# A change to a kernel

A Trainium2 kernel in raw Bass. Each change is traced through the code before it is run; then its result is given, and at the end why.

## The inputs

The reference program's inputs, by name, type and shape:

~~~text
x: float32 [64, 32, 256]
ctx_1024: float32 [64, 257, 256]
L0_xattn_Wq: float32 [256, 256]
L0_xattn_bq: float32 [256]
L0_xattn_Wk: float32 [256, 256]
L0_xattn_bk: float32 [256]
L0_xattn_Wv: float32 [256, 256]
L0_xattn_bv: float32 [256]
L0_xattn_Wo: float32 [256, 256]
L0_xattn_bo: float32 [256]
L0_attn_W_attn: float32 [768, 256]
L0_attn_b_attn: float32 [768]
L0_attn_W_proj: float32 [256, 256]
L0_attn_b_proj: float32 [256]
L0_ffn_router_w: float32 [8, 256]
L0_ffn_router_b: float32 [8]
L0_ffn_expert_w: float32 [8, 256, 256]
L0_ffn_expert_b: float32 [8, 256]
~~~

## The kernel

This version passes the check below. Parts that the changes do not touch are left out, as marked.

~~~python
from contextlib import ExitStack
import concourse.bass as bass
from concourse import mybir
F32 = mybir.dt.float32
BF16 = mybir.dt.bfloat16
I32 = mybir.dt.int32
ALU = mybir.AluOpType
ACT = mybir.ActivationFunctionType
AX = mybir.AxisListType
P = 128
B, LQ, D = 64, 32, 256
LK = 257
# ... lines 13 to 16 left out
G = 4
NG = B // G
T = 4
ROWS = G * T
W = LK + 1
SCALE = 0.25
EPS = 1e-5
SHIFT = 8.0
ROUND = 1.5 * 2.0 ** 23
TOL = 2e-5
GUESS = (-0.0292, -0.0017, -0.1859, 0.264)
ACT_ROWS = (range(4), range(4, 7), range(7, 10))
DVE_ROWS = range(10, 16)
JUNK = 4
SLOW_STEPS = 40
class Tile:
# ... lines 33 to 35 left out
    def plus(self, d):
        return Tile(self.i, self.c + d, self.per)
    def from_two(self):
        return not (isinstance(self.n, int) and self.c < 2)
def normalise(nc, block, x_sb, ident, x_nt, sbuf, psum, sem):
    stats = sbuf("ln_stats", [P, NG, 6])
    mv = sbuf("ln_mv", [P, NG, 2])
    var, inv, root = sbuf("ln_var", [P, NG]), sbuf("ln_inv", [P, NG]), sbuf("ln_root", [P, NG])
# ... lines 44 to 48 left out
    def vector(dve):
        v = nc.vector
        for g in range(NG):
            ins = v.bn_stats(stats[:, g, :], x_sb[:, g, :])
# ... lines 53 to 60 left out
        v.reciprocal(inv[:, :], var[:, :]).then_inc(inv_made, 1)
        dve.wait_ge(root_made, 1)
        dve.wait_ge(inv_made, 1)
        v.tensor_tensor(inv[:, :], root[:, :], root[:, :], ALU.mult).then_inc(dve_ln, 1)
        dve.wait_ge(dve_ln, 4)
        v.tensor_tensor(inv[:, :], inv[:, :], var[:, :], ALU.mult).then_inc(dve_ln, 1)
        dve.wait_ge(dve_ln, 5)
        v.tensor_scalar(inv[:, :], inv[:, :], -0.5, 1.5, ALU.mult, ALU.add).then_inc(dve_ln, 1)
        dve.wait_ge(dve_ln, 6)
        v.tensor_tensor(root[:, :], root[:, :], inv[:, :], ALU.mult).then_inc(dve_ln, 1)
        dve.wait_ge(dve_ln, 7)
        for g in range(NG):
            if g >= 2:
                dve.wait_ge(turned, g - 1)
            v.tensor_scalar(x_n[:, g % 2, :], x_sb[:, g, :], mv[:, g, 0:1], root[:, g:g + 1], ALU.subtract, ALU.mult
                            ).then_inc(normed, 1)
    def scalar(act):
        act.wait_ge(inv_made, 1)
        nc.scalar.activation(root[:, :], inv[:, :], ACT.Sqrt).then_inc(root_made, 1)
# ... lines 80 to 83 left out
    def tensor(pe):
        for g in range(NG):
# ... lines 86 to 88 left out
            for c in range(NC):
                mm = nc.tensor.transpose(turned_ps[:, g % 2, c * P:(c + 1) * P], x_n[:, g % 2, c * P:(c + 1) * P], ident[:, :])
            mm.then_inc(turned, 1)
    return vector, scalar, tensor, kept
def queries(nc, a, x_sb, ident, quad_mask, wk, wv, wo, bk, q_t, vl_dram, row):
    with ExitStack() as ctx:
        sb = lambda name, shape, dt=F32: ctx.enter_context(nc.sbuf_tensor(name, shape, dt))
        sem = lambda name: ctx.enter_context(nc.semaphore(name))
# ... lines 97 to 102 left out
        last = sb("last", [P, NC, B])
# ... lines 104 to 112 left out
        with nc.Block() as block:
            ln_vector, ln_scalar, ln_tensor, ln_kept = normalise(nc, block, x_sb, ident, x_nt, sb, ps, sem)
            @block.sync
            def _(sp):
                sp.dma_start(x_sb[:, :, :], a["x"]).then_inc(x_in, 16)
                sp.dma_start(ident[:, :], a["ident"]).then_inc(c_in, 16)
                sp.dma_start(quad_mask[:, :], a["quad_mask"]).then_inc(c_in, 16)
                for t, name in ((wq, "wq"), (wk, "wk"), (wv, "wv"), (wo, "wo"), (bq, "bq"), (bk, "bk"), (bv, "bv"),
                                (bo, "bo"), (last, "ctx_last")):
                    sp.dma_start(t[:], a[name]).then_inc(w_in, 16)
                sp.wait_ge(widened, 1)
                sp.dma_start(vl_dram, vl_wide[:, :, :]).then_inc(vl_out, 16)
# ... lines 125 to 131 left out
            def _(dve):
# ... lines 133 to 136 left out
                for c in range(NC):
                    ins = nc.vector.tensor_copy(bv_b[:, c, :], bv[:, c:c + 1].to_broadcast([P, P]))
# ... lines 139 to 147 left out
                nc.vector.tensor_tensor(x_sb[:, :, :], x_sb[:, :, :], row[:, :].unsqueeze(1).to_broadcast([P, NG, D]),
# ... lines 149 to 151 left out
            def _(act):
                ln_scalar(act)
                act.wait_ge(prepared, 4)
                for k in range(8):
                    act.wait_ge(q_made, k + 1)
                    m, n = k % 2, k // 2
                    nc.scalar.activation(q_t[:, m, n * 512:(n + 1) * 512], q_ps[:, k % 2, :], ACT.Identity,
                                         bias=bq_s[:, m:m + 1], scale=SCALE).then_inc(q_kept, 1)
            @block.tensor
            def _(pe):
# ... lines 162 to 164 left out
                for c in range(NC):
                    mm = nc.tensor.matmul(last_ps[:, 0:D], last[:, c, :], wv[:, c, :], start=(c == 0), stop=(c == NC - 1))
                mm.then_inc(last_made, 1)
                pe.wait_ge(prepared, 4)
                for c in range(NC):
                    nc.tensor.matmul(row_ps[:, 0:D], bv_b[:, c, :], wo[:, c, :], start=(c == 0), stop=False)
# ... lines 171 to 175 left out
                        pe.wait_ge(q_kept, k - 1)
                    for c in range(NC):
                        mm = nc.tensor.matmul(q_ps[:, k % 2, :], wq[:, c, m * P:(m + 1) * P], x_nt[:, c, n * 512:(n + 1) * 512],
                                              start=(c == 0), stop=(c == NC - 1))
                    mm.then_inc(q_made, 1)
def build(nc, a, out):
    with ExitStack() as kernel_ctx:
        keep = lambda name, shape, dt=F32: kernel_ctx.enter_context(nc.sbuf_tensor(name, shape, dt))
# ... lines 184 to 194 stand in the diff
        wk = sb("wk", [P, NC, D])
        wv = sb("wv", [P, NC, D])
        wo = sb("wo", [P, NC, D])
        bk = sb("bk", [P, NC])
        q_t = sb("q_t", [P, NC, B * LQ])
# ... lines 200 to 209 stand in the diff
        ctx_sb = sb("ctx_sb", [P, 2, G, NC, LK])
        k_t = sb("k_t", [P, 2, NC, W])
        q_bd = sb("q_bd", [P, 2, NC, P])
        v_sb = sb("v_sb", [P, 4, G, 2, D])
        s_sb = sb("s_sb", [P, 4, G, T, W])
        sh_sb = sb("sh_sb", [P, 2, G, T, W])
        a_t = sb("a_t", [P, 2, 2, T * P])
        al_t = sb("al_t", [T, 2, P])
        vl = sb("vl", [T, 2, G, D])
        om = sb("om", [P, 2, NC, T, LQ])
        pair_sum = sb("pair_sum", [P, NC, 2, LQ])
        o_sb = sb("o_sb", [P, 2, NC * P])
        y_sb = sb("y_sb", [P, D])
# ... lines 223 to 229 stand in the diff
        top_sum, above, per_mean, lin = small("top_sum"), small("above"), small("per_mean"), small("lin")
        tau = small("tau")
        low = small("low")
        total, ratio, inv = small("total"), small("ratio"), small("inv")
        count = small("count")
        step_ = small("step_")
        neg4, inv4 = small("neg4", 2), small("inv4", 2)
        f4, d4 = small("f4"), small("d4")
        neg5 = small("neg5", 2)
        weight_sum = small("weight_sum", 2)
        off = small("off")
# ... lines 241 to 247 left out
        vl_in = [sem("vl_in0"), sem("vl_in1")]
        k_made, k_kept = sem("k_made"), sem("k_kept")
        v_made, v_kept = sem("v_made"), sem("v_kept")
        s_made, s_kept, sh_kept = sem("s_made"), sem("s_kept"), sem("sh_kept")
        bd_made = sem("bd_made")
        tau4_made, f4_made, tau5_made = sem("tau4_made"), sem("f4_made"), sem("tau5_made")
        weights_made, a_turned, a_kept = sem("weights_made"), sem("a_turned"), sem("a_kept")
        o_made, o_copied, o_masked = sem("o_made"), sem("o_copied"), sem("o_masked")
# ... lines 256 to 263 stand in the diff
                peeled(c)
            with e.Fori(0, (NG - 4) // 4) as i:
                for c in range(3, 7):
                    step(Tile(i, c), True, True, True, True, True)
            for c in range(NG - 1, NG + 3):
                peeled(c)
        with nc.Block() as block:
            @block.sync
            def _(sp):
# ... lines 273 to 275 left out
                def load_vl(g):
                    with nc.allow_non_contiguous_dma(reason="one row of 1 KiB for each quad"):
                        sp.dma_start(vl[:, g.c % 2], vl_dram[bass.ds(g.n * G, G)].rearrange("b t n -> t b n")
# ... lines 279 to 298 left out
            def _(pool):
                def block_diagonal(n, par, first):
                    if not first:
                        pool.wait_ge(s_made, n * 2 - 2)
                    qv = q_t[:, :, bass.ds(n * LQ, LQ)].unsqueeze(2).to_broadcast([P, NC, T, LQ])
                    mv = quad_mask[:, :].unsqueeze(1).unsqueeze(3).to_broadcast([P, NC, T, LQ])
                    nc.gpsimd.tensor_tensor(q_bd[:, par].rearrange("p c (j q) -> p c j q", j=T), qv, mv,
                                            ALU.mult).then_inc(bd_made, 1)
                def gather_output(g, b):
                    n = g.n * G + b
                    pool.wait_ge(o_copied, n + 1)
                    mv = quad_mask[:, :].unsqueeze(1).unsqueeze(3).to_broadcast([P, NC, T, LQ])
# ... lines 311 to 314 left out
                                            ALU.add).then_inc(o_paired, 1)
                    pool.wait_ge(o_paired, n + 1)
                    if b == 0 and not (g.c < 2 and isinstance(g.n, int)):
                        pool.wait_ge(y_made, g.n - 1)
                    nc.gpsimd.tensor_tensor(o_t[:, g.c % 2, :, b * LQ:(b + 1) * LQ], pair_sum[:, :, 0, :], pair_sum[:, :, 1, :],
                                            ALU.add).then_inc(o_kept, 1)
                    pool.wait_ge(o_kept, n + 1)
                def residual(g):
# ... lines 323 to 330 stand in the diff
                        if outputs:
# ... lines 332 to 337 stand in the diff
                def keys(g, b):
                    n = g.n * G + b
                    if b == 0:
                        pe.wait_ge(ctx_in[g.c % 2], (g.half + 1) * 16)
                    for m in range(NC):
                        if not (g.c == 0 and b == 0):
                            pe.wait_ge(k_kept, n * 2 + (m - 1))
                        for c in range(NC):
                            mm = nc.tensor.matmul(k_ps[:, m, 0:LK], wk[:, c, m * P:(m + 1) * P],
                                                  ctx_sb[:, g.c % 2, b, c, :], start=(c == 0), stop=(c == NC - 1))
                        mm.then_inc(k_made, 1)
                def values(g, b):
# ... lines 350 to 352 left out
                    for j in range(2):
                        for c in range(NC):
                            mm = nc.tensor.matmul(v_ps[:, j * D:(j + 1) * D], ctx_sb[:, g.c % 2, b, c, j * P:(j + 1) * P],
                                                  wv[:, c, :], start=(c == 0), stop=(c == NC - 1))
# ... lines 357 to 368 left out
                def turn(g, b):
                    n = g.n * G + b
                    pe.wait_ge(weights_made, n + 1)
# ... lines 372 to 376 left out
                    for t in range(T):
                        for j in range(2):
                            nc.tensor.transpose(t_ps[:, (j * T + t) * P:(j * T + t + 1) * P],
                                                s_sb[:, g.c % 4, b, t, j * P:(j + 1) * P], ident[:, :])
                    nc.tensor.transpose(o_ps[0:T, D:D + P], s_sb[:, g.c % 4, b, :, LM], ident[:, :]
# ... lines 382 to 398 left out
                def project(g, outputs):
                    pe.wait_ge(o_kept, g.n * G + G)
                    pe.wait_ge(o_copied, g.n * G + G)
                    if outputs:
                        pe.wait_ge(a_kept, g.n * G + G + 1)
                    for c in range(NC):
                        mm = nc.tensor.matmul(o_ps[:, D:2 * D], o_t[:, g.c % 2, c, :], wo[:, c, :],
                                              start=(c == 0), stop=(c == NC - 1))
                    mm.then_inc(y_made, 1)
                def step(k, loads, search, refines, outputs, projects):
                    nxt, old = k.plus(1), k.plus(-2)
                    for b in range(G):
                        if loads:
                            keys(nxt, b)
                        if b and loads:
                            scores(nxt, b - 1, 1)
                        if b == 0 and search:
                            scores(k, G - 1, 1)
                        if outputs:
                            turn(old, b)
                        if loads:
                            values(nxt, b)
                        if b == 0 and projects:
                            project(k.plus(-3), outputs)
                        if outputs:
                            output(old, b)
                        if loads:
                            scores(nxt, b, 0)
                steps(pe, step)
            @block.scalar
            def _(act):
                def keep_keys(g, b):
                    n = g.n * G + b
                    for m in range(NC):
# ... lines 433 to 435 left out
                        nc.scalar.activation(k_t[:, b % 2, m, 0:LK], k_ps[:, m, 0:LK], ACT.Identity, bias=bk[:, m:m + 1],
                                             accum_out=k_t[:, b % 2, m, LK:W]).then_inc(k_kept, 1)
# ... lines 438 to 450 left out
                def keep_projected(g, outputs):
                    act.wait_ge(y_made, g.n + 1)
                    if outputs:
# ... lines 454 to 457 left out
                def keep_scores(g, b, pair):
                    n = g.n * G + b
                    act.wait_ge(s_made, n * 2 + (pair + 1))
                    if b == 0 and pair == 0 and g.from_two():
                        act.wait_ge(tau4_made, g.n - 1)
                    nc.scalar.activation(s_sb[:, g.c % 4, b, 2 * pair:2 * pair + 2, :], s_ps[:, :, 0:W], ACT.Copy
                                         ).then_inc(s_kept, 1)
                    nc.scalar.activation(sh_sb[:, g.c % 2, b, 2 * pair:2 * pair + 2, :], s_ps[:, :, 0:W], ACT.Copy,
                                         bias=SHIFT).then_inc(sh_kept, 1)
                len_act = DVE_ROWS[0]
                def exact_excess(g, rows):
                    for r in rows:
                        if r == 0:
                            act.wait_ge(tau4_made, g.n + 1)
                        if r >= JUNK:
                            act.wait_ge(f4_made, g.n * len_act + (r - JUNK + 1))
                        nc.scalar.activation(junk_a[:, r % JUNK, :], s_sb[:, g.c % 4, r // T, r % T, 0:LK], ACT.Relu,
                                             bias=neg4[:, g.c % 2, r:r + 1], accum_out=f4[:, 0, r:r + 1]).then_inc(f4_made, 1)
                def weights(g, b):
                    if b == 0:
                        act.wait_ge(tau5_made, g.n + 1)
                    for t in range(T):
                        row, r = s_sb[:, g.c % 4, b, t, 0:LK], b * T + t
                        ins = nc.scalar.activation(row, row, ACT.Relu, bias=neg5[:, g.c % 2, r:r + 1],
                                                   accum_out=weight_sum[:, g.c % 2, r:r + 1])
                    ins.then_inc(weights_made, 1)
# ... lines 484 to 491 left out
                def step(k, loads, search, refines, outputs, projects):
                    nxt, last, old = k.plus(1), k.plus(-1), k.plus(-2)
                    for b in range(G):
                        if loads:
                            keep_keys(nxt, b)
                        if b and loads:
                            keep_scores(nxt, b - 1, 1)
                        if b == 0 and search:
                            keep_scores(k, G - 1, 1)
                        if outputs:
                            keep_turned(old, b)
                            if b < G - 1:
                                weights(old, b + 1)
                            keep_output(old, b)
                        if b == 0 and projects:
                            keep_projected(k.plus(-3), outputs)
                        if loads:
                            keep_scores(nxt, b, 0)
                            keep_values(nxt, b)
                        if refines and b < 3:
                            exact_excess(last, ACT_ROWS[b])
                        if refines and b == G - 1:
                            weights(last, 0)
                steps(act, step)
            @block.vector
            def _(dve):
                class Chain:
                    def __init__(self, semaphore, per):
                        self.sem, self.per = semaphore, per
                    def start(self, g):
                        self.g, self.n = g, 0
                    def __call__(self, ins, meanwhile=None):
                        self.n += 1
                        ins.then_inc(self.sem, 1)
                        if meanwhile:
                            meanwhile()
                        dve.wait_ge(self.sem, self.g.n * self.per + self.n)
                    def post(self, ins):
                        self.n += 1
                        ins.then_inc(self.sem, 1)
                    def settle(self, open_=0):
# ... lines 533 to 539 stand in the diff
                        if r % T == 0:
                            dve.wait_ge(s_kept, (g.n * G + r // T) * 2 + 2)
                            dve.sem_inc(dve_waited, 1)
                        ins = v.max(top[:, r, :], s_sb[:, g.c % 4, r // T, r % T, 0:LK])
                        if r == ROWS - 1:
                            ins.then_inc(top_made, 1)
# ... lines 546 to 561 stand in the diff
                    for r in range(ROWS):
                        row = sh_sb[:, g.c % 2, r // T, r % T, 0:LK]
                        if r >= JUNK:
                            newton.settle(JUNK - 1)
                        newton.post(v.scalar_tensor_tensor(junk_v[:, r % JUNK, :], row, t[:, 0, r:r + 1], row, ALU.is_gt,
                                                           ALU.mult, accum_out=total[:, 0, r:r + 1]))
                    newton.settle()
                def newton_round(t, fast, inverse, meanwhile):
                    other = lambda j: lambda: meanwhile(j)
                    newton(v.reciprocal(inv[:, 0, :], t[:, 0, :]), other(0))
                    newton(v.tensor_tensor(ratio[:, 0, :], total[:, 0, :], inv[:, 0, :], ALU.mult), other(1))
                    newton(v.tensor_scalar(count[:, 0, :], ratio[:, 0, :], -0.45, ROUND, ALU.add, ALU.add), other(2))
# ... lines 574 to 608 stand in the diff
                        largest(k, range(3 * T, ROWS))
                        dve.wait_ge(top_made, k.n + 1)
                        first_guess(k)
                        newton.start(k)
                        dve.wait_ge(sh_kept, (k.n + 1) * (2 * G))
                        newton(v.tensor_tensor(tau[:, 0, :], tau[:, 0, :], low[:, 0, :], ALU.max))
                        sums_above(k, tau)
                        newton_round(tau, True, inv[:, 0, :], lambda j: exact_excess(last, DVE_ROWS[j:j + 1]) if refines else None)
                        sums_above(k, tau)
                        newton_round(tau, True, inv[:, 0, :], lambda j: largest(nxt, (j,)) if loads and j < T else None)
                        sums_above(k, low)
                    else:
                        if refines:
# ... lines 622 to 653 stand in the diff
                dve.wait_ge(flag_made, 1)
                nc.vector.tensor_copy(flag[:, :], least_all[:, :]).then_inc(flag_made, 1)
                dve.wait_ge(flag_made, 2)
            @block.tensor
            def _(pe):
                pe.wait_ge(least_made, 1)
                nc.tensor.transpose(turned[0:1, 0:P], least[:, :], ident[:, :]).then_inc(flag_turned, 1)
                pe.wait_ge(flag_turned, 1)
def general_cross_attention(nc, a, x_sb, ident, quad_mask, flag, wk, wv, wo, bk, q_t, vl_dram, row):
    with ExitStack() as ctx:
        sb = lambda name, shape, dt=F32: ctx.enter_context(nc.sbuf_tensor(name, shape, dt))
        sem = lambda name: ctx.enter_context(nc.semaphore(name))
        ps = lambda name, shape: ctx.enter_context(nc.psum_tensor(name, shape, F32))
        ctx_sb = sb("g_ctx", [P, G, NC, LK])
        vl = sb("g_vl", [T, G, D])
        k_t = sb("g_k", [P, NC, LK])
        q_bd = sb("g_bd", [P, NC, P])
        v_sb = sb("g_v", [P, 2, D])
        s_sb = sb("g_s", [P, T, LK])
        zeros = sb("g_zeros", [P, LK])
        junk = sb("g_junk", [P, 2, T, LK])
        low, excess, count, inv, neg = (sb(f"g_{n}", [P, T]) for n in ("low", "excess", "count", "inv", "neg"))
# ... lines 676 to 688 left out
        v_made, v_kept, newton, stepped, w_made, turned, a_kept = (sem(f"g_{n}") for n in (
            "v_made", "v_kept", "newton", "stepped", "w_made", "turned", "a_kept"))
        o_made, o_masked, o_kept, y_made, y_kept = (sem(f"g_{n}") for n in ("o_made", "o_masked", "o_kept", "y_made", "y_kept"))
        START, EACH = 3, 4
        with nc.Block() as block:
            def needed(e):
                return e.If(e.value_load(flag[0:1, 0:1], min_val=0, max_val=1) < 1)
            @block.sync
            def _(sp):
                with needed(sp):
                    sp.dma_start(x_sb[:, :, :], a["x"]).then_inc(row_in, 16)
                    with sp.Fori(0, NG) as g:
# ... lines 701 to 704 left out
                        with nc.allow_non_contiguous_dma(reason="one row of 1 KiB for each quad"):
                            sp.dma_start(vl[:, :, :], vl_dram[bass.ds(g * G, G)].rearrange("b t n -> t b n")
# ... lines 707 to 709 left out
            def _(pool):
                with needed(pool):
                    with pool.Fori(0, B) as n:
                        pool.wait_ge(s_made, n)
                        qv = q_t[:, :, bass.ds(n * LQ, LQ)].unsqueeze(2).to_broadcast([P, NC, T, LQ])
                        mv = quad_mask[:, :].unsqueeze(1).unsqueeze(3).to_broadcast([P, NC, T, LQ])
# ... lines 716 to 719 left out
            def _(pe):
                with needed(pe):
                    with pe.Fori(0, NG) as g:
                        pe.wait_ge(loaded, g * 16 + 16)
                        pe.wait_ge(vl_loaded, g * 16 + 16)
                        for b in range(G):
                            n = g * G + b
                            pe.wait_ge(v_kept, n)
                            for m in range(NC):
                                for c in range(NC):
                                    mm = nc.tensor.matmul(kv_ps[:, m, 0:LK], wk[:, c, m * P:(m + 1) * P], ctx_sb[:, b, c, :],
# ... lines 731 to 735 left out
                            for t in range(T):
                                h = slice(64 * (t % 2), 64 * (t % 2) + 64)
                                mm = nc.tensor.matmul(s_ps[:, t, 0:LK], q_bd[h, t // 2, :], k_t[h, t // 2, :],
                                                      start=True, stop=True)
                            mm.then_inc(s_made, 1)
                            for j in range(2):
                                for c in range(NC):
                                    mm = nc.tensor.matmul(kv_ps[:, j, 0:D], ctx_sb[:, b, c, j * P:(j + 1) * P], wv[:, c, :],
# ... lines 744 to 748 left out
                            for t in range(T):
                                for j in range(2):
                                    nc.tensor.transpose(t_ps[:, j, t * P:(t + 1) * P], s_sb[:, t, j * P:(j + 1) * P], ident[:, :])
                            nc.tensor.transpose(o_ps[0:T, D:D + P], s_sb[:, :, LM], ident[:, :]).then_inc(turned, 1)
# ... lines 753 to 766 left out
                        for c in range(NC):
                            mm = nc.tensor.matmul(y_ps[:, 0:D], o_t[:, c, :], wo[:, c, :], start=(c == 0), stop=(c == NC - 1))
# ... lines 769 to 771 left out
            def _(act):
                with needed(act):
                    with act.Fori(0, B) as n:
                        act.wait_ge(k_made, n + 1)
                        for m in range(NC):
                            ins = nc.scalar.activation(k_t[:, m, :], kv_ps[:, m, 0:LK], ACT.Identity, bias=bk[:, m:m + 1])
                        ins.then_inc(k_kept, 1)
                        act.wait_ge(s_made, n + 1)
                        nc.scalar.activation(s_sb[:, :, :], s_ps[:, :, 0:LK], ACT.Copy).then_inc(s_kept, 1)
# ... lines 781 to 787 left out
            def _(dve):
                v = nc.vector
                with needed(dve):
# ... lines 791 to 793 left out
                    v.tensor_tensor(x_sb[:, :, :], x_sb[:, :, :], row[:, :].unsqueeze(1).to_broadcast([P, NG, D]), ALU.add
                                    ).then_inc(row_added, 1)
                    dve.wait_ge(row_added, 1)
                    with dve.Fori(0, NG) as g:
                        for b in range(G):
# ... lines 799 to 801 left out
                            v.tensor_reduce(low[:, :], s_sb[:, :, :], AX.X, ALU.max).then_inc(newton, 1)
                            dve.wait_ge(newton, done + 1)
                            v.tensor_scalar(low[:, :], low[:, :], -1.0, None, ALU.add).then_inc(newton, 1)
                            dve.wait_ge(newton, done + 2)
                            dve.sem_inc(dve_waited, 1)
                            with dve.Fori(0, SLOW_STEPS) as k:
                                at = done + k * EACH + 2
                                for t in range(T):
                                    v.scalar_tensor_tensor(junk[:, 0, t, :], s_sb[:, t, :], low[:, t:t + 1], zeros[:, :],
                                                           ALU.subtract, ALU.max, accum_out=excess[:, t:t + 1])
                                    ins = v.tensor_scalar(junk[:, 1, t, :], s_sb[:, t, :], low[:, t:t + 1], None, ALU.is_gt,
                                                          ALU.add, accum_out=count[:, t:t + 1])
                                ins.then_inc(newton, 1)
                                dve.wait_ge(newton, at + 1)
                                v.tensor_scalar(count[:, :], count[:, :], 1.0, None, ALU.max).then_inc(newton, 1)
                                dve.wait_ge(newton, at + 2)
                                v.reciprocal(inv[:, :], count[:, :]).then_inc(newton, 1)
                                dve.wait_ge(newton, at + 3)
                                v.scalar_tensor_tensor(inv[:, :], excess[:, :], -1.0, inv[:, :], ALU.add, ALU.mult
                                                       ).then_inc(newton, 1)
                                dve.wait_ge(newton, at + 4)
                                v.scalar_tensor_tensor(low[:, :], inv[:, :], 0.0, low[:, :], ALU.max, ALU.add
                                                       ).then_inc(stepped, 1)
                                dve.wait_ge(stepped, n * SLOW_STEPS + k + 1)
                            v.tensor_scalar(neg[:, :], low[:, :], -1.0, None, ALU.mult).then_inc(newton, 1)
                            dve.wait_ge(newton, done + START + EACH * SLOW_STEPS)
                            for t in range(T):
                                ins = v.tensor_scalar(s_sb[:, t, :], s_sb[:, t, :], neg[:, t:t + 1], 0.0, ALU.add, ALU.max)
# ... lines 830 to 832 left out
                            mv = quad_mask[:, :].unsqueeze(1).unsqueeze(3).to_broadcast([P, NC, T, LQ])
                            v.tensor_tensor(om[:, :, :, :], ov, mv, ALU.mult).then_inc(o_masked, 1)
                            dve.wait_ge(o_masked, n + 1)
                            v.tensor_reduce(o_t[:, :, b * LQ:(b + 1) * LQ], om[:, :, :, :].rearrange("p c j q -> p c q j"),
                                            AX.X, ALU.add).then_inc(o_kept, 1)
                            dve.wait_ge(o_kept, n + 1)
                        dve.wait_ge(y_made, g + 1)
                        xt = x_sb[:, bass.ds(g, 1), :].rearrange("p o d -> p (o d)")
# ... lines 841 to 843 left out
def attention_and_experts(nc, a, x_sb, ident, quad_mask, out):
    with ExitStack() as ctx:
        sb = lambda name, shape, dt=F32: ctx.enter_context(nc.sbuf_tensor(name, shape, dt))
        sem = lambda name: ctx.enter_context(nc.semaphore(name))
# ... lines 848 to 864 left out
        q_t, k_t = sb("s_q", [P, 2, NC, P]), sb("s_k", [P, 2, NC, P])
# ... lines 866 to 868 left out
        s_sb = sb("s_s", [P, 2, T * G, LQ])
        top, den, inv = sb("s_top", [P, T * G]), sb("s_den", [P, T * G]), sb("s_inv", [P, T * G])
# ... lines 871 to 912 left out
        def head_mask(n):
            return quad_mask[:, :].unsqueeze(1).unsqueeze(3).to_broadcast([P, n, T, LQ])
        with nc.Block() as block:
# ... lines 916 to 930 left out
            def _(pool):
# ... lines 932 to 939 left out
                def block_diagonal(g):
                    pool.wait_ge(qk_kept, g.n + 1)
                    if g.from_two():
                        pool.wait_ge(s_made, g.n - 1)
                    for c in range(NC):
                        qv = q_t[:, g.c % 2, c, :].rearrange("p (b q) -> p b q", b=G).unsqueeze(2).to_broadcast([P, G, T, LQ])
                        ins = nc.gpsimd.tensor_tensor(q_bd[:, g.c % 2, c].rearrange("p b (j q) -> p b j q", j=T), qv,
                                                      head_mask(G), ALU.mult)
                    ins.then_inc(bd_made, 1)
                def residual_input(g):
                    if g.from_two():
# ... lines 951 to 953 left out
                    xt = x_sb[:, bass.ds(g.n, 1), :].rearrange("p o d -> p (o d)")
                    nc.gpsimd.tensor_tensor(xr[:, g.c % 2, :], xt, row[:, :], ALU.add).then_inc(xr_made, 1)
                def gather_output(g, c):
# ... lines 957 to 965 left out
                    if c == 0 and g.from_two():
# ... lines 967 to 970 left out
                def step(k, prepares, projects, attends, leads, ends):
                    if attends:
                        residual_input(k)
                    if leads:
                        root_of(k.plus(-1))
                    if projects:
                        block_diagonal(k.plus(1))
# ... lines 978 to 982 left out
            def _(pe):
# ... lines 984 to 989 left out
                def turn_first(g):
# ... lines 991 to 993 left out
                    for c in range(NC):
                        mm = nc.tensor.transpose(a_ps[:, c * P:(c + 1) * P], xn1[:, g.c % 2, c * P:(c + 1) * P], ident[:, :])
# ... lines 996 to 1009 left out
                def scores(g):
# ... lines 1011 to 1014 left out
                    for t in range(T):
                        h = slice(64 * (t % 2), 64 * (t % 2) + 64)
                        for b in range(G):
                            at = (t // 2 * G + b) * LQ
                            mm = nc.tensor.matmul(s_ps[:, t % 2, at:at + LQ], q_bd[h, g.c % 2, t // 2, b, :],
                                                  k_t[h, g.c % 2, t // 2, b * LQ:(b + 1) * LQ], start=True, stop=True)
                    mm.then_inc(s_made, 1)
                def turn_probs(g):
                    pe.wait_ge(probs_made, g.n + 1)
                    for t in range(T):
                        mm = nc.tensor.transpose(s_ps[:, t % 2, t // 2 * P:(t // 2 + 1) * P],
                                                 s_sb[:, g.c % 2, t * G:(t + 1) * G, :].rearrange("p b k -> p (b k)"), ident[:, :])
# ... lines 1027 to 1046 left out
                def turn_second(g):
# ... lines 1048 to 1050 left out
                    for c in range(NC):
                        mm = nc.tensor.transpose(c_ps[:, D + c * P:D + (c + 1) * P], xn2[:, g.c % 2, c * P:(c + 1) * P], ident[:, :])
# ... lines 1053 to 1058 left out
                def turn_gates(g, leads):
# ... lines 1060 to 1064 left out
                    nc.tensor.transpose(c_ps[0:E, D:D + P], gate[:, g.c % 2, :], ident[:, :]).then_inc(gate_turned, 1)
# ... lines 1066 to 1077 left out
                def step(k, prepares, projects, attends, leads, ends):
                    nxt, last, done = k.plus(1), k.plus(-1), k.plus(-2)
                    if attends:
                        scores(k)
                    if projects:
                        turn_first(nxt)
                    if ends:
                        experts(done, 0)
                    if leads:
                        project_out(last)
                    if ends:
                        experts(done, 1)
                    if projects:
                        project_in(nxt)
# ... lines 1092 to 1110 left out
            def _(act):
# ... lines 1112 to 1136 left out
                def step(k, prepares, projects, attends, leads, ends):
                    nxt, last, done = k.plus(1), k.plus(-1), k.plus(-2)
                    if projects:
                        act.wait_ge(turned1, nxt.n + 1)
                        nc.scalar.activation(xt1[:, nxt.c % 2].rearrange("p c n -> p (c n)"), a_ps[:, 0:D], ACT.Copy).then_inc(kept1, 1)
# ... lines 1142 to 1160 left out
                    if leads:
                        act.wait_ge(turned2, last.n + 1)
# ... lines 1163 to 1166 left out
                    if leads:
                        act.wait_ge(r_top_made, last.n + 1)
# ... lines 1169 to 1172 left out
            def _(dve):
# ... lines 1174 to 1200 left out
                class Chain:
                    def __init__(self, semaphore, per):
                        self.sem, self.per = semaphore, per
                    def start(self, g):
                        self.g, self.n = g, 0
                    def __call__(self, ins):
                        self.n += 1
                        ins.then_inc(self.sem, 1)
                        dve.wait_ge(self.sem, self.g.n * self.per + self.n)
                    def end(self):
                        assert self.n == self.per, self.n
                soft, second, route, total = Chain(softmax, 4), Chain(dve_second, 6), Chain(dve_route, 4), Chain(dve_total, 4)
                def normalise_first(g):
# ... lines 1214 to 1221 left out
                    v.tensor_scalar(xn1[:, g.c % 2, :], xt, mean, root, ALU.subtract, ALU.mult).then_inc(normed1, 1)
# ... lines 1223 to 1245 left out
                def mask_scores(g):
# ... lines 1247 to 1249 left out
                    for u in range(2):
                        for w in range(2):
                            t = 2 * w + u
                            ins = v.tensor_tensor(sv[:, t * G:(t + 1) * G, :],
# ... lines 1254 to 1257 left out
                    v.tensor_tensor(sv, sv, top[:, :].unsqueeze(2).to_broadcast([P, T * G, LQ]), ALU.subtract).then_inc(masked, 1)
                def normalise_probs(g):
# ... lines 1260 to 1263 left out
                    v.tensor_tensor(sv, sv, inv[:, :].unsqueeze(2).to_broadcast([P, T * G, LQ]), ALU.mult).then_inc(probs_made, 1)
                def likeliest(g):
                    dve.wait_ge(l_made, g.n + 1)
                    v.tensor_reduce(r_top[:, :], c_ps[:, D:D + E], AX.X, ALU.max, negate=True).then_inc(r_top_made, 1)
# ... lines 1268 to 1280 left out
                def combine(g, p):
                    at = acc[:, g.c % 2, :]
# ... lines 1283 to 1287 left out
                    for e in (2 * p, 2 * p + 1):
                        ins = v.scalar_tensor_tensor(at, e_ps[:, p % 2, (e % 2) * D:(e % 2 + 1) * D], gate[:, g.c % 2, e:e + 1],
# ... lines 1290 to 1294 left out
                def add_biases(g):
                    dve.wait_ge(eb_made, g.n + 1)
                    at = acc[:, g.c % 2, :]
                    v.tensor_tensor(at, c_ps[:, 0:D], at, ALU.add).then_inc(eb_taken, 1)
                    dve.wait_ge(eb_taken, g.n + 1)
                def step(k, prepares, projects, attends, leads, ends):
                    last, done = k.plus(-1), k.plus(-2)
# ... lines 1302 to 1365 left out
~~~

## The check

Each version is built for the chip and then run in the instruction-level simulator with its race detector on. The run must end, and the outputs must be finite and agree with the reference within bounds. A version can fail by a data race, a semaphore race, a deadlock, NaN or inf, wrong values, a read of memory that it has not written, or a refusal by the build. The simulator fills memory that was never written with NaN and refuses most reads of bytes that still belong to an earlier tile.

## Change 1, to the kernel above

~~~diff
--- before.py
+++ after.py
@@ -184,11 +184,11 @@
         x_sb = keep("x_sb", [P, NG, D])
         ident = keep("ident", [P, P])
         quad_mask = keep("quad_mask", [P, T])
-        ok = keep("ok", [P, ROWS])
+        miss = keep("miss", [P, ROWS])
         flag = keep("flag", [1, 1], I32)
-        cross_attention(nc, a, x_sb, ident, quad_mask, ok, flag)
+        cross_attention(nc, a, x_sb, ident, quad_mask, miss, flag)
         attention_and_experts(nc, a, x_sb, ident, quad_mask, out)
-def cross_attention(nc, a, x_sb, ident, quad_mask, ok, flag):
+def cross_attention(nc, a, x_sb, ident, quad_mask, miss, flag):
     with ExitStack() as ctx:
         sb = lambda name, shape, dt=F32: ctx.enter_context(nc.sbuf_tensor(name, shape, dt))
         sem = lambda name: ctx.enter_context(nc.semaphore(name))
@@ -200,10 +200,10 @@
         vl_dram = nc.dram_tensor("last_values", [B, T, D], F32, kind="Internal").ap()
         row = sb("row", [P, D])
         queries(nc, a, x_sb, ident, quad_mask, wk, wv, wo, bk, q_t, vl_dram, row)
-        fast_cross_attention(nc, a, x_sb, ident, quad_mask, ok, wk, wv, wo, bk, q_t, vl_dram)
-        raise_flag(nc, ident, ok, flag)
+        fast_cross_attention(nc, a, x_sb, ident, quad_mask, miss, wk, wv, wo, bk, q_t, vl_dram)
+        raise_flag(nc, ident, miss, flag)
         general_cross_attention(nc, a, x_sb, ident, quad_mask, flag, wk, wv, wo, bk, q_t, vl_dram, row)
-def fast_cross_attention(nc, a, x_sb, ident, quad_mask, ok, wk, wv, wo, bk, q_t, vl_dram):
+def fast_cross_attention(nc, a, x_sb, ident, quad_mask, miss, wk, wv, wo, bk, q_t, vl_dram):
     with ExitStack() as ctx:
         sb = lambda name, shape, dt=F32: ctx.enter_context(nc.sbuf_tensor(name, shape, dt))
         sem = lambda name: ctx.enter_context(nc.semaphore(name))
@@ -223,7 +223,7 @@
         o_t = sb("o_t", [P, 2, NC, P])
         junk_v = sb("junk_v", [P, JUNK, LK], BF16)
         junk_x = sb("junk_x", [P, 2, LK], BF16)
-        zero = sb("zero", [P, 1])
+        zero, one = sb("zero", [P, 1]), sb("one", [P, 1])
         junk_a = sb("junk_a", [P, JUNK, LK], BF16)
         small = lambda name, n=1, dt=F32: sb(name, [P, n, ROWS], dt)
         top = sb("top", [P, ROWS, 8])
@@ -256,8 +256,9 @@
         o_paired, o_kept = sem("o_paired"), sem("o_kept")
         y_made, y_copied, y_kept = sem("y_made"), sem("y_copied"), sem("y_kept")
         top_made, dve_first, d4_made = sem("top_made"), sem("dve_first"), sem("d4_made")
+        pool_first = sem("pool_first")
         dve_waited = sem("dve_waited")
-        dve_newton, dve_guess, dve_exact, dve_out = (sem(n) for n in ("dve_newton", "dve_guess", "dve_exact", "dve_out"))
+        dve_newton, dve_guess, dve_exact, checked = (sem(n) for n in ("dve_newton", "dve_guess", "dve_exact", "checked"))
         def steps(e, step):
             peeled = lambda c: step(Tile(0, c), *(0 <= c + d < NG for d in (1, 0, -1, -2, -3)))
             for c in range(-1, 3):
@@ -323,8 +324,30 @@
                     pool.wait_ge(y_copied, g.n + 1)
                     xt = x_sb[:, bass.ds(g.n, 1), :].rearrange("p o d -> p (o d)")
                     nc.gpsimd.tensor_tensor(xt, y_sb[:, :], xt, ALU.add).then_inc(y_kept, 1)
+                def refine(g):
+                    pool.wait_ge(f4_made, (g.n + 1) * DVE_ROWS[0])
+                    pool.wait_ge(dve_exact, (g.n + 1) * len(DVE_ROWS))
+                    pool.wait_ge(tau4_made, g.n + 1)
+                    nc.gpsimd.tensor_tensor(d4[:, 0, :], f4[:, 0, :], one[:, 0:1].to_broadcast([P, ROWS]), ALU.subtract
+                                            ).then_inc(d4_made, 1)
+                    pool.wait_ge(d4_made, g.n * 2 + 1)
+                    nc.gpsimd.tensor_tensor(d4[:, 0, :], d4[:, 0, :], inv4[:, g.c % 2, :], ALU.mult).then_inc(d4_made, 1)
+                    pool.wait_ge(d4_made, g.n * 2 + 2)
+                    if g.from_two():
+                        pool.wait_ge(weights_made, (g.n - 1) * G)
+                    nc.gpsimd.tensor_tensor(neg5[:, g.c % 2, :], neg4[:, g.c % 2, :], d4[:, 0, :], ALU.subtract).then_inc(tau5_made, 1)
+                def check_sums(g):
+                    at = g.n * 3
+                    pool.wait_ge(weights_made, g.n * G + G)
+                    nc.gpsimd.tensor_tensor(off[:, 0, :], weight_sum[:, g.c % 2, :], one[:, 0:1].to_broadcast([P, ROWS]), ALU.subtract
+                                            ).then_inc(checked, 1)
+                    pool.wait_ge(checked, at + 1)
+                    nc.gpsimd.tensor_tensor(off[:, 0, :], off[:, 0, :], off[:, 0, :], ALU.mult).then_inc(checked, 1)
+                    pool.wait_ge(checked, at + 2)
+                    nc.gpsimd.tensor_tensor(miss[:, :], off[:, 0, :], miss[:, :], ALU.add).then_inc(checked, 1)
+                    pool.wait_ge(checked, at + 3)
                 def step(k, loads, search, refines, outputs, projects):
-                    nxt, old = k.plus(1), k.plus(-2)
+                    nxt, last, old = k.plus(1), k.plus(-1), k.plus(-2)
                     for b in range(G):
                         if loads:
                             block_diagonal(nxt.n * G + b, b % 2, nxt.c == 0 and b < 2)
@@ -332,6 +355,13 @@
                             gather_output(old, b)
                         if b == 0 and projects:
                             residual(k.plus(-3))
+                        if b == 2 and refines:
+                            refine(last)
+                        if b == 3 and outputs:
+                            check_sums(old)
+                nc.gpsimd.memset(miss[:, :], 0.0)
+                nc.gpsimd.memset(one[:, :], 1.0).then_inc(pool_first, 1)
+                pool.wait_ge(pool_first, 1)
                 steps(pool, step)
             @block.tensor
             def _(pe):
@@ -533,7 +563,7 @@
                         dve.wait_ge(self.sem, self.g.n * self.per + (self.n - open_))
                     def end(self):
                         assert self.n == self.per, self.n
-                newton, guess, exact, result = Chain(dve_newton, 3 * ROWS + 32), Chain(dve_guess, 9), Chain(dve_exact, len(DVE_ROWS)), Chain(dve_out, 3)
+                newton, guess, exact = Chain(dve_newton, 3 * ROWS + 30), Chain(dve_guess, 9), Chain(dve_exact, len(DVE_ROWS))
                 v = nc.vector
                 def largest(g, rows):
                     for r in rows:
@@ -546,16 +576,21 @@
                 def first_guess(g):
                     guess.start(g)
                     eighth, largest_ = top[:, :, 7], top[:, :, 0]
-                    sums = s_sb[:, g.c % 4, :, :, LK].rearrange("p b t -> p (b t)")
-                    guess(v.tensor_reduce(top_sum[:, 0, :], top[:, :, :], AX.X, ALU.add))
-                    guess(v.scalar_tensor_tensor(above[:, 0, :], eighth, -8.0, top_sum[:, 0, :], ALU.mult, ALU.add))
-                    guess(v.tensor_scalar(low[:, 0, :], top_sum[:, 0, :], 8 * SHIFT - 1, 0.125, ALU.add, ALU.mult))
-                    guess(v.scalar_tensor_tensor(low[:, 0, :], largest_, SHIFT - 1, low[:, 0, :], ALU.add, ALU.max))
-                    guess(v.scalar_tensor_tensor(per_mean[:, 0, :].rearrange("p (b t) -> p b t", t=T), s_sb[:, g.c % 4, :, :, LK], -1.0 / LK,
-                                                 eighth.rearrange("p (b t) -> p b t", t=T), ALU.mult, ALU.add))
-                    guess(v.tensor_scalar(lin[:, 0, :], per_mean[:, 0, :], GUESS[3], GUESS[1], ALU.mult, ALU.add))
-                    guess(v.tensor_tensor(lin[:, 0, :], lin[:, 0, :], above[:, 0, :], ALU.mult))
-                    guess(v.scalar_tensor_tensor(lin[:, 0, :], per_mean[:, 0, :], GUESS[2], lin[:, 0, :], ALU.mult, ALU.add))
+                    guess.post(v.tensor_reduce(top_sum[:, 0, :], top[:, :, :], AX.X, ALU.add))
+                    guess.post(v.scalar_tensor_tensor(per_mean[:, 0, :].rearrange("p (b t) -> p b t", t=T), s_sb[:, g.c % 4, :, :, LK], -1.0 / LK,
+                                                      eighth.rearrange("p (b t) -> p b t", t=T), ALU.mult, ALU.add))
+                    guess.settle(1)
+                    guess.post(v.scalar_tensor_tensor(above[:, 0, :], eighth, -8.0, top_sum[:, 0, :], ALU.mult, ALU.add))
+                    guess.settle(1)
+                    guess.post(v.tensor_scalar(lin[:, 0, :], per_mean[:, 0, :], GUESS[3], GUESS[1], ALU.mult, ALU.add))
+                    guess.post(v.tensor_scalar(low[:, 0, :], top_sum[:, 0, :], 8 * SHIFT - 1, 0.125, ALU.add, ALU.mult))
+                    guess.settle(1)
+                    guess.post(v.tensor_tensor(above[:, 0, :], lin[:, 0, :], above[:, 0, :], ALU.mult))
+                    guess.settle(1)
+                    guess.post(v.scalar_tensor_tensor(low[:, 0, :], largest_, SHIFT - 1, low[:, 0, :], ALU.add, ALU.max))
+                    guess.settle(1)
+                    guess.post(v.scalar_tensor_tensor(lin[:, 0, :], per_mean[:, 0, :], GUESS[2], above[:, 0, :], ALU.mult, ALU.add))
+                    guess.settle()
                     guess(v.scalar_tensor_tensor(tau[:, 0, :], lin[:, 0, :], GUESS[0] + SHIFT, eighth, ALU.add, ALU.add))
                     guess.end()
                 def sums_above(g, t):
@@ -574,35 +609,26 @@
                     newton(v.tensor_scalar(count[:, 0, :], count[:, 0, :], -ROUND, 1.0, ALU.add, ALU.max), other(3))
                     newton(v.reciprocal(inverse, count[:, 0, :]), other(4))
                     newton(v.scalar_tensor_tensor(ratio[:, 0, :], total[:, 0, :], -1.0, inverse, ALU.add, ALU.mult), other(5))
-                    newton(v.tensor_tensor(low[:, 0, :], low[:, 0, :], ratio[:, 0, :], ALU.max), other(6))
                     if fast:
-                        newton(v.tensor_tensor(step_[:, 0, :], ratio[:, 0, :], tau[:, 0, :], ALU.subtract), other(7))
-                        newton(v.scalar_tensor_tensor(inv[:, 0, :], step_[:, 0, :], 0.25, count[:, 0, :], ALU.mult, ALU.mult))
-                        newton(v.tensor_tensor(inv[:, 0, :], inv[:, 0, :], step_[:, 0, :], ALU.mult))
-                        newton(v.tensor_tensor(inv[:, 0, :], inv[:, 0, :], ratio[:, 0, :], ALU.add))
-                        newton(v.tensor_tensor(tau[:, 0, :], inv[:, 0, :], low[:, 0, :], ALU.max))
-                def check_sums(g):
-                    dve.wait_ge(weights_made, g.n * G + G)
-                    result.start(g)
-                    result(v.tensor_scalar(off[:, 0, :], weight_sum[:, g.c % 2, :], 1.0, None, ALU.subtract))
-                    result(v.tensor_tensor(off[:, 0, :], off[:, 0, :], off[:, 0, :], ALU.mult))
-                    result(v.scalar_tensor_tensor(ok[:, :], off[:, 0, :], TOL * TOL, ok[:, :], ALU.is_le, ALU.mult))
+                        newton.post(v.tensor_tensor(step_[:, 0, :], ratio[:, 0, :], tau[:, 0, :], ALU.subtract))
+                        newton.post(v.tensor_tensor(low[:, 0, :], low[:, 0, :], ratio[:, 0, :], ALU.max))
+                        meanwhile(6)
+                        newton.settle(1)
+                        newton(v.scalar_tensor_tensor(inv[:, 0, :], step_[:, 0, :], 0.25, count[:, 0, :], ALU.mult, ALU.mult), other(7))
+                        newton(v.tensor_tensor(inv[:, 0, :], inv[:, 0, :], step_[:, 0, :], ALU.mult), other(8))
+                        newton(v.tensor_tensor(tau[:, 0, :], inv[:, 0, :], ratio[:, 0, :], ALU.add), other(9))
+                    else:
+                        newton(v.tensor_tensor(low[:, 0, :], low[:, 0, :], ratio[:, 0, :], ALU.max), other(6))
                 def exact_excess(g, rows):
                     for r in rows:
                         if r == DVE_ROWS[0]:
                             exact.start(g)
+                            dve.wait_ge(tau4_made, g.n + 1)
                         if r >= DVE_ROWS[0] + 2:
                             exact.settle(1)
                         exact.post(v.scalar_tensor_tensor(junk_x[:, r % 2, :], s_sb[:, g.c % 4, r // T, r % T, 0:LK],
                                                           neg4[:, g.c % 2, r:r + 1], zero[:, 0:1].to_broadcast([P, LK]), ALU.add,
                                                           ALU.max, accum_out=f4[:, 0, r:r + 1]))
-                def refine(g):
-                    dve.wait_ge(f4_made, (g.n + 1) * DVE_ROWS[0])
-                    exact.settle()
-                    exact.end()
-                    v.scalar_tensor_tensor(d4[:, 0, :], f4[:, 0, :], -1.0, inv4[:, g.c % 2, :], ALU.add, ALU.mult).then_inc(d4_made, 1)
-                    dve.wait_ge(d4_made, g.n + 1)
-                    v.tensor_tensor(neg5[:, g.c % 2, :], neg4[:, g.c % 2, :], d4[:, 0, :], ALU.subtract).then_inc(tau5_made, 1)
                 def step(k, loads, search, refines, outputs, projects):
                     nxt, last, old = k.plus(1), k.plus(-1), k.plus(-2)
                     if search:
@@ -622,32 +648,30 @@
                             exact_excess(last, DVE_ROWS)
                         if loads:
                             largest(nxt, range(T))
-                    if refines:
-                        refine(last)
                     if search:
                         newton_round(low, False, inv4[:, k.c % 2, :], lambda j: largest(nxt, (T + j,)) if loads and j < T else None)
                         v.tensor_scalar(neg4[:, k.c % 2, :], low[:, 0, :], -1.0, SHIFT, ALU.mult, ALU.add).then_inc(tau4_made, 1)
                         newton.end()
                     elif loads:
                         largest(nxt, range(T, 2 * T))
-                    if outputs:
-                        check_sums(old)
                     if loads:
                         largest(nxt, range(2 * T, 3 * T))
-                v.memset(ok[:, :], 1.0)
                 v.memset(zero[:, :], 0.0).then_inc(dve_first, 1)
                 dve.wait_ge(dve_first, 1)
                 steps(dve, step)
-def raise_flag(nc, ident, ok, flag):
+def raise_flag(nc, ident, miss, flag):
     with ExitStack() as ctx:
         sb = lambda name, shape, dt=F32: ctx.enter_context(nc.sbuf_tensor(name, shape, dt))
         sem = lambda name: ctx.enter_context(nc.semaphore(name))
+        ok, ok_made = sb("ok", [P, ROWS]), sem("ok_made")
         least, least_all = sb("least", [P, 1]), sb("least_all", [1, 1])
         turned = ctx.enter_context(nc.psum_tensor("flag_ps", [P, 512], F32))
         least_made, flag_turned, flag_made = sem("least_made"), sem("flag_turned"), sem("flag_made")
         with nc.Block() as block:
             @block.vector
             def _(dve):
+                nc.vector.tensor_scalar(ok[:, :], miss[:, :], TOL * TOL, None, ALU.is_le).then_inc(ok_made, 1)
+                dve.wait_ge(ok_made, 1)
                 nc.vector.tensor_reduce(least[:, :], ok[:, :], AX.X, ALU.min).then_inc(least_made, 1)
                 dve.wait_ge(flag_turned, 1)
                 nc.vector.tensor_reduce(least_all[:, :], turned[0:1, 0:P], AX.X, ALU.min).then_inc(flag_made, 1)
~~~

### Trace

1. The diff, hunk by hunk.
   - `ok` becomes `miss` ([P, ROWS], kept) and is passed through the calls. `one` is added ([P, 1]).
   - Semaphores: `pool_first` is added and `checked` replaces `dve_out`.
   - Pool gains `refine` (reads `f4`, `inv4`, `neg4`; writes `d4`, `neg5`; increments `d4_made`, `tau5_made`) and `check_sums` (`off`, `miss`, `checked`). Its `step` calls them at b == 2 and b == 3, after two memsets.
   - DVE: the Newton chain length becomes `3 * ROWS + 30`. `first_guess` is reordered with `post`/`settle(1)`. The fast round loses its last max.
   - DVE: `check_sums` and `refine` go, and `exact_excess` gains a wait on `tau4_made`.
   - `raise_flag` computes `ok` from `miss`.

2. Chain lengths.
   - Guess: top_sum, per_mean, above, lin, low, above, low, lin, tau make 9, which agrees with `Chain(dve_guess, 9)`.
   - Newton: 1 for the opening max, 3 × 16 for the sums, 11 for each of two fast rounds (6 + 2 + 3), and 7 for the last round. That is 1 + 48 + 22 + 7 = 78 = 48 + 30. `newton.end()` holds.

3. Does `first_guess` read unsettled values? `settle(1)` waits for all but the newest instruction.
   - Op 3 (above) needs op 1; the wait is for 1.
   - Op 4 (lin) needs op 2; the wait is for 2. Op 5 (low) needs op 1.
   - Op 6 needs ops 3 and 4; the wait is for 4.
   - Op 7 needs op 5; the wait is for 5.
   - Op 8 needs op 6 and overwrites lin, which op 6 read; the wait is for 6.
   - Op 9 follows a full `settle()`.

   Each read is covered, and the algebra is the old one.

4. The fast round: `step_` and `low` are posted, then `newton.settle(1)` covers `step_`. `inv` is overwritten after `ratio`, its last reader, has completed. `low` is next read in `sums_above(k, low)` or a later max, after further full waits. Dropping the max with `low` makes tau equal to ratio plus a nonnegative term. This changes an iterate only; `low` still takes its own maximum. The indices 6 to 9 passed to `DVE_ROWS[j:j+1]` give empty ranges, and `j < T` guards `largest`.

5. Operands of the Pool instructions: all are SBUF fp32 `tensor_tensor` with broadcasts, and none touches PSUM. `one` and `miss` are set before `pool.wait_ge(pool_first, 1)`. Both memsets cover all partitions, and by the Trainium skill's GPSIMD page a Q7 core takes up the next instruction only after finishing its own share, so the second memset covers the first. Between dependent Pool instructions there are waits on `d4_made` or `checked`.

6. Could Pool's `refine(last)` at b == 2 deadlock? It needs ten `f4_made` per tile (ACT rows at b = 0, 1, 2), six `dve_exact`, tau4 and, from tile 2 on, ACT's `weights_made` for all weights of tile g-2. ACT reaches b = 2 with `block_diagonal` for b = 0..2 already issued by Pool. The DVE's exact rows lie in the first fast round, which needs only `sh_kept` of tile k, issued by ACT at b = 0. `check_sums(old)` needs `weights(old, 1..3)`, issued by ACT at b = 0..2 of the same step. No cycle appears.

7. `neg5` and `weight_sum`: `refine` waits for `weights_made` >= (g-1)*4, all weights of tile g-2, the last readers of that half. `weight_sum` of tile g is next written by weights of g+2, behind tau5 of g+2, which Pool issues after `check_sums(g)` has ended. Both close.

8. With `refine` on another engine, what keeps the DVE from overwriting `f4`, `inv4` and `neg4` before Pool reads them? Middle trip, k = 8: Pool `refine(7)` runs in step 8. ACT's `weights(7, 0)` at the end of step 8 waits on `tau5_made` >= 8. In step 9 ACT issues `keep_scores(9, 3, 1)` at b = 0, after that wait. The DVE in step 9 executes `dve.wait_ge(sh_kept, (k.n + 1) * (2 * G))` = 80, which includes that increment. So the DVE's step 9 writes of `f4` rows 10..15, of `inv4[1]` and of `neg4[1]` all come after `refine(7)`. Closed wherever `search` is true. ACT's own `f4` writes in step 9 follow its wait on tau5.

9. The last trips: does the same chain hold without `search`? The peeled tiles are c = 15, 16, 17, 18.
   - Step 15: search is true, loads is false. The DVE waits `sh_kept` >= 128, whose last increment comes from ACT's `keep_scores(15, 3, 1)` at b = 0 of step 15. ACT has then passed only `weights(13, 0)`, so this proves `refine(13)` done, not `refine(14)`.
   - In its first fast round of step 15 the DVE writes `f4` rows 10..15 for tile 14. Pool's `refine(14)` reads all of `f4` in `tensor_tensor(d4[:, 0, :], f4[:, 0, :], ...)` some time after that.
   - Step 16: search is false, refines is true. The DVE goes to `exact_excess(last, DVE_ROWS)` with last = 15.

10. Waits of the DVE between those two points: `newton` waits on `dve_newton`, its own increments. There is no `largest`, as loads is false. In step 16, `dve.wait_ge(tau4_made, 16)` is met by the DVE's own increment at the end of step 15, and `exact.settle(1)` is again its own semaphore. None of them is raised by Pool, or by ACT after its wait on `tau5_made` for tile 14.

    So the write `accum_out=f4[:, 0, 10:11]` for tile 15 has no order against Pool's read of `f4[:, 0, :]` for tile 14.

11. Is there an indirect edge, through `tau4_made` or `dve_exact`? Both point from the DVE to Pool, the wrong way for a write-after-read. Before the change `refine` stood in the DVE stream, where its wait on `d4_made` ended that read before the next tile's rows. The removed block took that order with it. In time the DVE has two more passes of 16 row operations before step 16, while Pool must pass `gather_output(13, 0..2)` behind `o_copied`; the bytes may well come out right, yet no semaphore says so.

12. `raise_flag`: `ok` is written and waited on before the reduce. `miss` sums squares over 16 tiles, a stricter test than per-tile comparison; a raised flag would only send the work to the general path. No wrong value follows.

13. Weighing: chains, guesses, Pool waits and space for tiny tensors close. One place stays open: the unpaired write of `f4` rows 10..15 in the first drained step (k = 16) against Pool's `refine(14)`. A detector that works from ordering should report it regardless of timing; one that needs real overlap might miss it. The forecast is a data race on `f4`.

Verdict before the run: it fails with a data race (chance of passing: 17 in 100).

### Result

The version failed with a data race.

~~~text
RaceCondition: Single-core race (core 0)
WRITE(f4) without proper synchronization with prior op READ(f4) which is Pool instruction #333, but this WRITE is only synchronized with Pool instructions through #316.
Prior Instruction I-1085 :  PL TensorTensor wait:S[tau4_made]>=15 out=[dt.float32@d4_set:[[16, 128], [1, 16]]] in=[dt.float32@f4_set:[[16, 128], [1, 16]], dt.float32@one_set:[[1, 128], [0, 16]]] op=AluOpType.subtract  update:S[d4_made]++1
Current Instruction I-6591 : DVE TensorScalarPtr wait:S[tau4_made]>=16 out=[dt.bfloat16@junk_x_set:[[514, 128], [1, 257]], dt.float32@f4_set+10:[[16, 128], [1, 1]]] in=[dt.float32@s_sb_set+14964:[[16512, 128], [1, 257]], dt.float32@neg4_set+26:[[32, 128], [1, 1]], dt.float32@zero_set:[[1, 128], [0, 257]]] op0=AluOpType.add reverse0=False op1=AluOpType.max reverse1=False apply_transpose=False is_tensor_scalar_addr=False is_scalar_tensor_tensor=True is_tensor_tensor_scan=False negate_second_output=False  update:S[dve_exact]++1
~~~

## Trying a fix

Steps 9 and 10 found it. Pool instruction #333, waiting on `tau4_made` >= 15, is `refine(14)`'s subtract. I-6591, writing `f4` offset 10 behind `tau4_made` >= 16, is the DVE's first row for tile 15. Waiting for `d4_made` >= 29 (14 * 2 + 1) orders them.

~~~diff
--- before.py
+++ after.py
@@ -646,4 +646,5 @@
                     else:
                         if refines:
+                            dve.wait_ge(d4_made, last.n * 2 - 1)
                             exact_excess(last, DVE_ROWS)
                         if loads:
~~~

The wait runs only at k = 16, where `last.n` is 15. Count 29 comes from the very subtract that reads `f4`, and increment 30 follows Pool's own wait for 29, so no semaphore race arises. `refine(14)` needs only counts from earlier DVE steps, so no cycle appears. `inv4` and `neg4` are not written in that step. The remaining risk is a later fault in the drained steps or in `raise_flag`. Chance of passing: 90 in 100.

The patched version passed the check.

The run confirms that the wait ends the race; the patched version was not run on a chip. It cures the fault, adding order only at k = 16: the DVE's rows for tile 15 now wait until that Pool subtraction has ended. The forecast's "needs only counts from earlier DVE steps" is false: `refine` also waits for ACT's `f4_made` and `weights_made`. The head of `exact_excess`, guarded for tile 0, should also serve.

## Why change 1 failed

The rule comes from the message and the Trainium skill's overview: engines run in parallel and only semaphores order them. In the passing kernel `refine` sat in the DVE stream, and its `dve.wait_ge(d4_made, g.n + 1)` ended the read before the next rows. A chip could overwrite `f4` early and give tile 14 wrong weights. Whether timing would ever allow it was not run.

The trace in hindsight. Steps 9 to 11 decided it, naming the tile, the step without `search` and the missing edge from Pool to the DVE.

Step 6 is false in "which needs only `sh_kept` of tile k". Ahead of that round the DVE also runs `largest(k, range(3 * T, ROWS))`, which waits on `s_kept` for (k × 4 + 3) × 2 + 2, and then waits on `top_made`; in step 16 the rows lie in the `else` branch, outside any round. No deadlock follows from it.

Step 5 is false in "all are SBUF fp32 `tensor_tensor` with broadcasts": of the six new `tensor_tensor` instructions only the two that read `one` broadcast, and two memsets stand beside them. Nothing turns on it.

Recounted and sound: 78 Newton increments, 9 guesses, 80 and 128 for `sh_kept`. The pass of the patched version bears out the conclusions of steps 4, 6, 7 and 12 for this check. Step 12 leaned on the general path, partly left out. It also has the flag the wrong way round: `ALU.is_le` gives 1 where the test holds, and `needed` enters the general path where the flag is `< 1`, so a flag left at 0 sends the work there, not a raised one.

To carry over. When a consumer moves from the producer's engine to another, check that the next overwrite still waits for it, and walk the drained last steps separately, where a branch that carried the order indirectly no longer runs.
